# A change to a kernel

A Trainium2 kernel in raw Bass. Each change is traced through the code before it is run; then its result is given, and at the end why.

## The inputs

From the reference program:

~~~python
kernel_name = 'mk_early_fusion_d1_tok_img1024_r4_3e199c'
~~~

The reference program's inputs, by name, type and shape:

~~~text
x: float32 [32, 3, 96, 96]
txt: float32 [32, 128, 256]
L0_tok_W_lin: float32 [256, 768]
L0_tok_b_lin: float32 [256]
L0_tok_class_token: float32 [1, 1, 256]
L0_tok_position_embeddings: float32 [1, 37, 256]
L0_attn_Wq: float32 [256, 256]
L0_attn_bq: float32 [256]
L0_attn_Wk: float32 [256, 256]
L0_attn_bk: float32 [256]
L0_attn_Wv: float32 [256, 256]
L0_attn_bv: float32 [256]
L0_attn_Wp: float32 [256, 256]
L0_attn_bp: float32 [256]
L0_ffn_norm_weight: float32 [256]
L0_ffn_router_w: float32 [8, 256]
L0_ffn_router_b: float32 [8]
L0_ffn_fc1_w: float32 [8, 1024, 256]
L0_ffn_fc1_b: float32 [8, 1024]
L0_ffn_fc2_w: float32 [8, 256, 1024]
L0_ffn_fc2_b: float32 [8, 256]
~~~

## The kernel

This version passes the check below. Parts that the changes do not touch are left out, as marked.

~~~python
from contextlib import ExitStack
import numpy as np
import concourse.bass as bass
from concourse import mybir
F32 = mybir.dt.float32
F32R = mybir.dt.float32r
BF16 = mybir.dt.bfloat16
U32 = mybir.dt.uint32
I32 = mybir.dt.int32
ALU = mybir.AluOpType
ACT = mybir.ActivationFunctionType
AX = mybir.AxisListType
B, CH, IMG, PATCH = 32, 3, 96, 16
NP = (IMG // PATCH) ** 2
F = CH * PATCH * PATCH
D = 256
NTXT = 128
T = 1 + NP + NTXT
NH, HD = 16, 16
HC = 128 // HD
STEP = 4
TPAD = 168
S = TPAD // STEP * (STEP - 1)
TE = T + 1
NE, FF = 8, 1024
NTOK = B * T
CAP = NTOK // NE
# ... lines 28 to 31 left out
KD = D // 128
KFF = FF // 128
GB = 3
NG = -(-B // GB)
SEG = 128 // NE
SEGT = NTOK // SEG
A = 110
NA = CAP // A
NK = SEGT // A
NCOL = NK * NE * SEG
TPE = NK * SEG
NV = 5
HALF = CAP // 2
# ... lines 45 to 51 stand in the diff
HROWS = 112
PAIR = 2 * T
PADC = PAIR + 4
BIG0 = T - 128
SMALL = 65
SK = 28
XP = ((0, 1), (1, 4), (4, NG))
HP = ((0, 1), (1, 3), (3, 6), (6, NPAIR))
CF = {}
CB = {}
def _columns():
    f32, bf = {}, {}
    f32["ident"] = np.eye(128)
# ... lines 65 to 69 left out
    f32["same_expert"] = (p[:, None] // SEG == p[None, :] // SEG) * 1.0
    f32["earlier_seg"] = ((p[:, None] // SEG == p[None, :] // SEG) & (p[:, None] < p[None, :])) * 1.0
# ... lines 72 to 76 left out
    on_act = (i > NCAND - ONACT) * 0.5
    digits = [float(DIGIT ** (HALF_STEPS - 1 - t)) * -i + on_act for t in range(HALF_STEPS)]
    f32["cand_steps"] = np.broadcast_to(np.concatenate([d * TOP for d in digits] + digits), (128, STEPS * (NCAND + 1)))
    f32["cand_least"] = np.broadcast_to(np.where(i[1:] > NCAND - ONACT, 2.0 * CAP - NTOK, CAP), (128, NCAND))
    keys = np.array([s // (STEP - 1) * STEP + s % (STEP - 1) for s in range(S)])
    t = np.arange(T)
    m = np.where(keys[None, :] > t[:, None], NEG, 0.0)
    bf["ident_b"] = np.eye(128)
    bf["mask_big"] = np.tile(m[BIG0:, SK:], (1, 4))
    ms = np.zeros((128, NH * SK))
    ms[:BIG0] = np.tile(m[:BIG0, :SK], (1, NH))
    bf["mask_small"] = ms
    bf["iota"] = np.broadcast_to(np.arange(A), (128, A))
# ... lines 90 to 95 stand in the diff
        at = 0
        for name, a in cols.items():
            table[name] = (at, at + a.shape[1])
            at += a.shape[1]
        out.append(np.concatenate([np.asarray(a, np.float32) for a in cols.values()], axis=1).astype(dt))
    return out
def build(nc, xT, wl, h0, addrows, clsrows, minus, watt, vecs, rowv, w1, w2, const_f, const_b, out):
    ctx = ExitStack()
    with ctx:
        def sb(name, shape, dt=F32):
            return ctx.enter_context(nc.sbuf_tensor(name, shape, dt))
        def sem(name):
            return ctx.enter_context(nc.semaphore(name))
        xn_rows = nc.dram_tensor("xn_rows", (NTOK, D), F32, kind="Internal").ap()
# ... lines 110 to 117 left out
        vec_s = sb("vec_s", [128, 3 * KD + NE * KFF + KD * NE + NE * KD])
        bq_s, bk_s, bvT = [vec_s[:, i * KD:(i + 1) * KD] for i in range(3)]
        b1_s = vec_s[:, 3 * KD:3 * KD + NE * KFF].rearrange("p (e f) -> p e f", e=NE)
        rw_s = vec_s[:, 3 * KD + NE * KFF:3 * KD + NE * KFF + KD * NE].rearrange("p (k n) -> p k n", k=KD)
        b2_s = vec_s[:, 3 * KD + NE * KFF + KD * NE:].rearrange("p (e k) -> p e k", e=NE)
# ... lines 123 to 131 left out
        cnt, met = sb("cnt", [128, NCAND]), sb("met", [128, NCAND])
        digit, thr_s = sb("digit", [128, 1]), sb("thr_s", [128, 2])
        H = sb("H", [128, NT * D])
# ... lines 135 to 149 left out
        W1 = cut(H, 2, KD, FF)
        W2 = cut(H, 2, KFF, D)
        R_ARENA = sb("r_arena", [128, 8520])
        at[0] = 0
        xT_s = cut(R_ARENA, KF, B * NP)
# ... lines 155 to 164 left out
        h_raw = cut(R_ARENA, 4, HALF)
# ... lines 166 to 171 left out
        at[0] = NA * D + 4 * HALF
# ... lines 173 to 181 left out
        VAL = cut(R_ARENA, NCOL, NV + 1, dt=BF16)
# ... lines 183 to 210 left out
        xeT_hi, xeT_lo = sb("xeT_hi", [128, KD, CAP], F32R), sb("xeT_lo", [128, KD, CAP], F32R)
        W1_hi, W1_lo = sb("W1_hi", [128, KD, FF], F32R), sb("W1_lo", [128, KD, FF], F32R)
        W2_hi, W2_lo = sb("W2_hi", [128, KFF, D], F32R), sb("W2_lo", [128, KFF, D], F32R)
        hT_hi, hT_lo = sb("hT_hi", [128, KFF, CAP], F32R), sb("hT_lo", [128, KFF, CAP], F32R)
        ps_all = ctx.enter_context(nc.psum_tensor("ps_all", [128, 8, 512], F32))
        def bank(i):
            return ps_all[:, i, :]
        def v_rows(i, w, j):
            return V[:, i].rearrange("p w x -> p (w x)")[:, w * 272 - 16 * w + j * 32:w * 272 - 16 * w + j * 32 + 32]
        x_in = [sem(f"x_in{i}") for i in range(3)]
        h_in = [sem(f"h_in{i}") for i in range(4)]
        wl_in, add_in, cf_in, cb_in, w_in, vec_in, row_in = [sem(n) for n in (
            "wl_in", "add_in", "cf_in", "cb_in", "w_in", "vec_in", "row_in")]
        addend_ready = sem("addend_ready")
        cls_moved = [sem(f"cls_moved{i}") for i in range(3)]
        moved = [sem(f"moved{i}") for i in range(NPAIR)]
        emb_mm, emb_ready = sem("emb_mm"), sem("emb_ready")
        bvB_ready, bpe_done, bpe_ready = sem("bvB_ready"), sem("bpe_done"), sem("bpe_ready")
        pinit_done, minus_in, minus_set = sem("pinit_done"), sem("minus_in"), sem("minus_set")
        ln1_chain, ln1_stats, rs1_chain, rs1_ready, xn1_ready = [sem(n) for n in (
            "ln1_chain", "ln1_stats", "rs1_chain", "rs1_ready", "xn1_ready")]
        ln2_chain, ln2_stats, rs2_chain, rs2_ready, xc_ready, xn2_ready = [sem(n) for n in (
            "ln2_chain", "ln2_stats", "rs2_chain", "rs2_ready", "xc_ready", "xn2_ready")]
        bp_added, t1_done, xnT_ready, q_done, q_ready, k_done, k_ready, v_done, v_ready = [sem(n) for n in (
            "bp_added", "t1_done", "xnT_ready", "q_done", "q_ready", "k_done", "k_ready", "v_done", "v_ready")]
        q_hi_ready, k_hi_ready, rows_done, max_ready, mt_done, mT_ready = [sem(n) for n in (
            "q_hi_ready", "k_hi_ready", "rows_done", "max_ready", "mt_done", "mT_ready")]
        st_done, exp_done, causal_done, pv_done, rs_sum, yT_ready, proj_done, resid_ready = [sem(n) for n in (
            "st_done", "exp_done", "causal_done", "pv_done", "rs_sum", "yT_ready", "proj_done", "resid_ready")]
        t2_done, xn2T_ready, logit_done, logit_ready = [sem(n) for n in (
            "t2_done", "xn2T_ready", "logit_done", "logit_ready")]
        h_stored = sem("h_stored")
        qk_packed = [sem(f"qk_packed{i}") for i in range(3)]
        m_packed = [sem(f"m_packed{i}") for i in range(3)]
        passed = {eng: sem(f"passed_{n}") for n, eng in (("pool", nc.gpsimd), ("act", nc.scalar), ("dve", nc.vector),
                                                       ("pe", nc.tensor), ("sp", nc.sync))}
        xnK_ready = sem("xnK_ready")
        xn_stored = [sem("xn_stored0"), sem("xn_stored1")]
        sm_chain, sm_shift, sm_exp, probs_ready, pt_done, R_ready = [sem(n) for n in (
            "sm_chain", "sm_shift", "sm_exp", "probs_ready", "pt_done", "R_ready")]
        bits_split, cand_ready, cand_chain, digit_ready = [sem(n) for n in (
            "bits_split", "cand_ready", "cand_chain", "digit_ready")]
        cnt_ready, cnt_act, tot_done, thr_ready = [sem(n) for n in ("cnt_ready", "cnt_act", "tot_done", "thr_ready")]
# ... lines 254 to 260 stand in the diff
        vals_ready, warm_set, warm_in, slot_chain, ohw_ready, idxw_done, wslot0_ready = [sem(n) for n in (
            "vals_ready", "warm_set", "warm_in", "slot_chain", "ohw_ready", "idxw_done", "wslot0_ready")]
        w1_in, w2_in = [sem("w1_in0"), sem("w1_in1")], [sem("w2_in0"), sem("w2_in1")]
        y_evac, yt_done = sem("y_evac"), sem("yt_done")
        w1_hi_ready, w1_split, w2_hi_ready, w2_split = [sem(n) for n in (
            "w1_hi_ready", "w1_split", "w2_hi_ready", "w2_split")]
        xe_hi_ready, gelu_done = sem("xe_hi_ready"), sem("gelu_done")
        def apart(eng):
            eng.sem_inc(passed[eng], 1)
        block = ctx.enter_context(nc.Block())
        ROUNDS = range(-4, B + 2)
        @block.sync
        def _(sp):
            cols = [slice(a * GB * NP, min(B, z * GB) * NP) for a, z in XP]
            def load_x(i):
                sp.dma_start(xT_s[:, :, cols[i]], xT[:, :, cols[i]]).then_inc(x_in[i], 16)
# ... lines 277 to 289 left out
            def pack(n):
# ... lines 291 to 296 left out
                for row, src in enumerate((q_hi, q_hi, q_lo)):
                    sp.dma_start(Qp[32 * row:32 * row + 32, i, :, :].bitcast(F32), src[:, h, :, :].bitcast(F32)).then_inc(qk_packed[i], 16)
                sp.wait_ge(k_ready, n + 1)
                for row, src in enumerate((k_hi, k_lo, k_hi)):
# ... lines 301 to 303 left out
            def pack_max(n):
                sp.wait_ge(mT_ready, n + 1)
                sp.dma_start(Qp[MROW:MROW + 2, n % 3, :, :].bitcast(F32), mT[0:NH, n % 2, :].bitcast(F32))\
                  .then_inc(m_packed[n % 3], 16)
# ... lines 308 to 329 left out
            move_embedded(3)
            load_h(3)
            for b in ROUNDS:
                n, u = divmod(b, 2)
                if 0 <= b + 2 < B:
                    pack(b + 2)
                if b == -1:
                    move_embedded(4)
                    move_embedded(5)
                    sp.wait_ge(h_in[2], 16)
                    sp.wait_ge(h_in[3], 16)
                    place_cls(3, NPAIR, 2)
                    move_embedded(6)
# ... lines 343 to 352 stand in the diff
            for e in range(2):
                sp.dma_start(W1[:, e, :, :], w1[e].rearrange("(k p) f -> p k f", p=128)).then_inc(w1_in[e], 16)
                sp.dma_start(W2[:, e, :, :], w2[e].rearrange("(k p) d -> p k d", p=128)).then_inc(w2_in[e], 16)
            def weights(e, u):
                sp.wait_ge(w1_split, KD * e - KD)
                apart(sp)
                sp.dma_start(W1[:, u, :, :], w1[e].rearrange("(k p) f -> p k f", p=128)).then_inc(w1_in[u], 16)
                sp.wait_ge(w2_split, KFF * e - KFF)
                apart(sp)
                sp.dma_start(W2[:, u, :, :], w2[e].rearrange("(k p) d -> p k d", p=128)).then_inc(w2_in[u], 16)
            with sp.Fori(1, NE // 2) as it:
                for u in range(2):
                    weights(2 * it + u, u)
            sp.wait_ge(scattered, 16 * NA * NE)
        @block.gpsimd
        def _(pool):
# ... lines 369 to 376 left out
            def rstd1(n):
                pool.wait_ge(ln1_stats, RT * n + RT)
                apart(pool)
                pool.tensor_scalar(vv[0:A, :], mv[0:A, :, 1], EPS, 1.0, ALU.add, ALU.mult).then_inc(rs1_chain, 1)
                pool.wait_ge(rs1_chain, n + 1)
                apart(pool)
                pool.tensor_tensor(rs[0:A, :], vv[0:A, :], kf("minus_half")[0:A], ALU.pow).then_inc(rs1_ready, 1)
            def add_bp(n):
                pool.wait_ge(xn1_ready, RT * n + RT)
                apart(pool)
                if n == 0:
                    pool.wait_ge(bpe_ready, 1)
                    apart(pool)
                for r in range(RT):
                    pool.tensor_tensor(H4[0:A, n, r, :], H4[0:A, n, r, :], bpe[0:A, :], ALU.add).then_inc(bp_added, 1)
            def scale2(p):
                pool.wait_ge(ln2_stats, RT * p + RT)
                apart(pool)
# ... lines 395 to 397 left out
                apart(pool)
                pool.tensor_tensor(rs2[0:A, :], vv2[0:A, :], kf("minus_half")[0:A], ALU.pow).then_inc(rs2_ready, 1)
            def norm_weight(p):
                if p >= 2:
                    pool.wait_ge(xn_stored[p % 2], 16 * (p // 2))
                    apart(pool)
                    pool.wait_ge(t2_done, 2 * p - 2)
                    apart(pool)
                if p == 0:
                    pool.wait_ge(row_in, 16)
                    apart(pool)
                for r in range(RT):
                    pool.wait_ge(xc_ready, RT * p + r + 1)
                    apart(pool)
                    pool.tensor_tensor(xn2[0:A, p % 2, r, :], xc[0:A, r, :], nw_s[0:A, :], ALU.mult)\
                        .then_inc(xn2_ready, 1)
            def keep_keys(n, u):
                if u == 0:
                    pool.wait_ge(xnT_ready, 2 * n + 2)
                    apart(pool)
                if n >= 2:
                    pool.wait_ge(v_done, 2 * n + u - 3)
                    apart(pool)
# ... lines 421 to 423 left out
            def zero_future(b, g):
                pool.wait_ge(exp_done, 4 * b + g + 1)
                apart(pool)
# ... lines 427 to 429 left out
            apart(pool)
            for b in ROUNDS:
                n, u = divmod(b, 2)
                has_s = 0 <= b < B
# ... lines 434 to 461 left out
            apart(pool)
# ... lines 463 to 467 left out
            apart(pool)
            pool.indirect_dma_start(xe[0:A, 0, :], None, xn_rows, bass.IndirectOffsetOnAxis(tok[0:A, 1, 0:1], 0),
                                    bounds_check=NTOK - 1).then_inc(warm_in, 16)
            for k in range(KD):
                pool.wait_ge(w1_hi_ready, k + 1)
                apart(pool)
                pool.tensor_tensor(W1_lo[:, k, :], W1[:, 0, k, :], W1_hi[:, k, :].bitcast(F32), ALU.subtract)\
                    .then_inc(w1_split, 1)
            for f in range(KFF):
                pool.wait_ge(w2_hi_ready, f + 1)
                apart(pool)
                pool.tensor_tensor(W2_lo[:, f, :], W2[:, 0, f, :], W2_hi[:, f, :].bitcast(F32), ALU.subtract)\
                    .then_inc(w2_split, 1)
            pool.wait_ge(warm_in, 16)
            def gather(e, u):
                pool.wait_ge(tok_ready, e + 1)
                apart(pool)
# ... lines 485 to 491 stand in the diff
                    pool.wait_ge(y_ready, NA * e + a + 1)
                    apart(pool)
                    if again and a == 0:
                        pool.wait_ge(scattered, 16 * NA * e)
                        apart(pool)
                    pool.indirect_dma_start(rows_out, bass.IndirectOffsetOnAxis(tok[0:A, u, a:a + 1], 0),
                                            yw[0:A, a, :], None, bounds_check=NTOK - 1,
                                            compute_op=ALU.add).then_inc(scattered, 16)
            def regather(e, u):
                pool.wait_ge(xet_done, 4 * e)
                apart(pool)
                gather(e, u)
# ... lines 504 to 513 left out
        def _(act):
# ... lines 515 to 524 left out
            def copy_xnT(n):
                for c in range(KD):
# ... lines 527 to 530 left out
                    act.activation(xnT[:, n % 2, c, 0:PAIR], bank(7 - c)[:, 0:PAIR], ACT.Copy).then_inc(xnT_ready, 1)
            def copy_q(n):
# ... lines 533 to 535 left out
                for c in range(KD):
                    act.activation(q_hi[:, n % 2, c, :], bank(6)[:, c * TE:(c + 1) * TE], ACT.Identity,
                                   bias=bq_s[:, c:c + 1]).then_inc(q_hi_ready, 1)
            def copy_k(n):
                act.wait_ge(k_done, n + 1)
                for c in range(KD):
                    act.activation(k_hi[:, n % 2, c, :], bank(7)[:, c * S:(c + 1) * S], ACT.Identity,
                                   bias=bk_s[:, c:c + 1]).then_inc(k_hi_ready, 1)
            def copy_v(n):
# ... lines 545 to 547 left out
                act.activation(V[0:S, n % 3, :, 0:D].rearrange("p w (j x) -> p w j x", x=32)[:, :, :, 0:HD],
                               bank(6)[0:S, 0:D].rearrange("p (j w d) -> p w j d", w=2, d=HD), ACT.Copy)\
# ... lines 550 to 558 left out
            def copy_xn2T(p):
                for c in range(KD):
# ... lines 561 to 563 left out
                    act.activation(xn2T[:, c, :], bank(7 - c)[:, 0:PAIR], ACT.Copy).then_inc(xn2T_ready, 1)
# ... lines 565 to 569 left out
            for b in ROUNDS:
                n, u = divmod(b, 2)
                if 0 <= b + 2 < B:
                    copy_q(b + 2)
                if 0 <= b < B:
                    exps(b, 0)
                if 0 <= b + 2 < B:
                    copy_k(b + 2)
                if 0 <= b < B:
                    exps(b, 1)
                if 0 <= b + 2 < B:
                    copy_v(b + 2)
                if 0 <= b < B:
# ... lines 583 to 585 left out
                if 0 <= b < B:
                    exps(b, 3)
                if u == 1 and 0 <= n - 1 < NPAIR:
                    copy_xn2T(n - 1)
            act.wait_ge(sm_shift, 1)
            act.activation(L[0:A, :, :], L[0:A, :, :], ACT.Exp).then_inc(sm_exp, 1)
            act.activation(warm[:, :], kf("row"), ACT.Sign)
            steps_of = kf("cand_steps").rearrange("p (t c) -> p t c", c=NCAND + 1)
            for step in range(STEPS):
                if step % HALF_STEPS == 0:
                    act.wait_ge(R_ready, step // HALF_STEPS + 1)
                    here = steps_of[:, step]
                else:
                    act.wait_ge(cand_ready, step // HALF_STEPS * (HALF_STEPS - 1) + step % HALF_STEPS)
                    here = cand[:, step % 2]
# ... lines 601 to 628 stand in the diff
                    act.wait_ge(fc2_done, 4 * e + q + 1)
                    if e >= 1 and c == 0:
# ... lines 631 to 640 stand in the diff
                gelus(e)
                if e + 1 < NE:
                    high_W1(e + 1, (e + 1) % 2, 16 * ((e + 1) // 2) + 16)
                evacuate(e, range(0, 2))
                if e + 1 < NE:
                    high_xeT(e + 1, range(0, 2))
                evacuate(e, range(2, 3))
                if e + 1 < NE:
                    high_xeT(e + 1, range(2, 4))
                evacuate(e, range(3, 4))
        @block.tensor
        def _(pe):
            def embed(g):
                n = min(GB, B - g * GB) * NP
                for i, (a, z) in enumerate(XP):
# ... lines 656 to 698 left out
            def row_scores(n, i, free):
# ... lines 700 to 705 left out
                if i < 4:
                    rows, cols, pairs, at_row, mask = 128, S, range(2 * i, 2 * i + 2), BIG0, kb("mask_big")
                    masked = dst[0:rows, 0:4 * S].rearrange("p (h s) -> p h s", s=S)[:, :, SK:S]
                else:
                    rows, cols, pairs, at_row, mask = SMALL, SK, range(HC), 0, kb("mask_small")[0:SMALL]
# ... lines 711 to 713 left out
                for j, h in enumerate(pairs):
                    mm = pe.matmul(dst[0:rows, 2 * j * cols:2 * (j + 1) * cols].rearrange("p (w s) -> p w s", w=2),
                                   Qp[0:MROW, q, h, at_row:at_row + rows], Kp[0:MROW, q, h, :, 0:cols],
# ... lines 717 to 825 left out
            def round_of(b):
                n, u = divmod(b, 2)
                has_q, has_r, has_s = b + 2 < B, b + 1 < B, b < B
# ... lines 829 to 876 left out
            for b in range(0, B + 2):
# ... lines 878 to 880 left out
                mm = pe.transpose(bank(0)[:, r * A:(r + 1) * A], pr_t[0:A, r * 128:(r + 1) * 128], ident[0:A, 0:A])
            mm.then_inc(pt_done, 1)
            for step in range(STEPS):
                pe.wait_ge(cnt_act, ONACT * (step + 1))
                pe.wait_ge(cnt_ready, (NCAND - ONACT) * (step + 1))
                pe.matmul(bank(3)[:, 0:NCAND], kf("same_expert"), cnt[:, :], start=True, stop=True).then_inc(tot_done, 1)
            pe.wait_ge(cnt2_ready, 2)
            pe.matmul(bank(1)[:, 0:1], kf("same_expert"), tk[:, 2:3], start=True, stop=True)
            pe.matmul(bank(1)[:, 1:2], kf("earlier_seg"), tk[:, 3:4], start=True, stop=True).then_inc(off_done, 1)
            pe.wait_ge(cnt2_ready, 3)
            pe.matmul(bank(2)[:, 0:1], kf("earlier_seg"), tk[:, 5:6], start=True, stop=True).then_inc(off_done, 1)
            pe.wait_ge(slots_ready, 1)
            for k in range(NK):
# ... lines 894 to 901 stand in the diff
                mm.then_inc(idx_done, 1)
            def first_weights():
                pe.wait_ge(ohw_ready, 1)
                for i in range(TPE):
                    mm = pe.matmul(bank(4)[0:A, 0:(NV - 2) * NA], ONEB[0:A, i, :],
                                   RHW[0:A, i, :, :].rearrange("p v a -> p (v a)"),
                                   start=(i == 0), stop=(i == TPE - 1))
                mm.then_inc(idxw_done, 1)
            def slot_values(e, again):
                pe.wait_ge(oh_ready, (NK + 1) * (e + 1))
                if again:
                    pe.wait_ge(xeT_ready, 4 * e)
                for i in range(TPE):
                    mm = pe.matmul(bank(6)[0:A, 0:NV * NA], ONEB[0:A, i, :],
                                   RHS[0:A, i, :, :].rearrange("p v a -> p (v a)"),
# ... lines 917 to 952 stand in the diff
                    if j == 1:
                        pe.wait_ge(y_evac, 4 * e + c + 1)
                    elif e >= 1:
                        pe.wait_ge(y_ready, NA * (e - 1) + 5 + c)
                    cols = slice(j * HALF, (j + 1) * HALF)
                    terms = [(w, h, f) for f in range(KFF)
# ... lines 959 to 965 stand in the diff
                        mm = pe.matmul(bank(4 + c)[:, 0:HALF], w[:, f, c * 128:(c + 1) * 128], h[:, f, cols],
                                       start=(i == 0), stop=(i == len(terms) - 1))
                    mm.then_inc(fc2_done, 1)
            y_place = ((0, 0), (0, D), (1, 0), (4, 0), (4, D), (5, 0))
            def output_rows(e, tiles):
                for a in tiles:
                    at_bank, at_col = y_place[a]
                    if a % 3 == 0:
                        pe.wait_ge(y_evac, 4 * e + 2 * (a // 3) + 2)
                    for c in range(KD):
                        mm = pe.transpose(bank(at_bank)[0:A, at_col + c * 128:at_col + (c + 1) * 128],
                                          yS[:, c, a * A:(a + 1) * A], ident)
                    mm.then_inc(yt_done, 1)
            first_tokens()
# ... lines 980 to 993 stand in the diff
                fc2(e, range(2, 3))
                output_rows(e, range(0, 3))
                if e + 1 < NE:
                    expert_transposes(e + 1, range(2, 4))
                fc2(e, range(3, 4))
            output_rows(NE - 1, range(3, NA))
        @block.vector
        def _(dve):
            dve.wait_ge(add_in, 32)
            dve.tensor_tensor(add_s[0:GB * NP, 0, :], add_s[0:GB * NP, 0, :], add_s[0:GB * NP, 1, :], ALU.add)\
               .then_inc(addend_ready, 1)
            dve.tensor_tensor(cls_s[:, 0, :], cls_s[:, 0, :], cls_s[:, 1, :], ALU.add).then_inc(addend_ready, 1)
            dve.wait_ge(addend_ready, 2)
            def embedded(g):
                n = min(GB, B - g * GB) * NP
# ... lines 1009 to 1011 left out
            def stats(n, s, m, chain, ready):
                for r in range(RT):
                    dve.bn_stats(s[0:A, r, :], H4[0:A, n, r, :]).then_inc(chain, 1)
                for r in range(RT):
                    dve.wait_ge(chain, RT * n + r + 1)
                    apart(dve)
                    dve.bn_aggr(m[0:A, r, :], s[0:A, r, :]).then_inc(ready, 1)
            def normalise(n, dst, m, r, ready):
                for t in range(RT):
                    dve.tensor_scalar(dst[0:A, t, :], H4[0:A, n, t, :], m[0:A, t, 0:1], r[0:A, t:t + 1],
                                      ALU.subtract, ALU.mult).then_inc(ready, 1)
# ... lines 1023 to 1032 left out
            def ln2_stats_of(p):
                dve.wait_ge(resid_ready, RT * p + RT)
                apart(dve)
# ... lines 1036 to 1046 left out
            def low_parts(n, src, bias, hi, lo, width, hi_ready, ready):
                dve.wait_ge(hi_ready, 2 * n + 2)
                for c in range(KD):
                    ins = dve.scalar_tensor_tensor(lo[:, n % 2, c, :], src[:, c * width:(c + 1) * width],
                                                   bias[:, c:c + 1], hi[:, n % 2, c, :].bitcast(F32),
                                                   ALU.add, ALU.subtract)
# ... lines 1053 to 1082 left out
            def copy_logits(p):
                dve.wait_ge(logit_done, p + 1)
                bias = rb_s[0:A, :].rearrange("p (o e) -> p o e", o=1).to_broadcast([A, RT, NE])
                dve.tensor_tensor(L[0:A, RT * p:RT * p + RT, :],
                                  bank(7)[0:A, 0:RT * NE].rearrange("p (r e) -> p r e", r=RT), bias, ALU.add)\
                   .then_inc(logit_ready, 1)
            def round_of(b):
                n, u = divmod(b, 2)
                has_q, has_r, has_s, has_p = -2 <= b < B - 2, -1 <= b < B - 1, 0 <= b < B, 0 <= n - 1 < NPAIR
# ... lines 1092 to 1151 left out
            dve.tensor_tensor(L[0:A], L[0:A], top, ALU.subtract).then_inc(sm_shift, 1)
# ... lines 1153 to 1157 left out
            inv = SEL[0:A, 2 * NT:3 * NT].rearrange("p (s k o) -> p s k o", k=NK, o=1).to_broadcast([A, SEG, NK, NE])
            dve.tensor_tensor(pr_t[0:A, :].rearrange("p (k e s) -> p s k e", k=NK, e=NE),
                              L[0:A].rearrange("p (s k) e -> p s k e", k=NK), inv, ALU.mult).then_inc(probs_ready, 1)
# ... lines 1161 to 1168 left out
            def weight(step):
                return -float(DIGIT ** (HALF_STEPS - 1 - step % HALF_STEPS)) * (TOP if step < HALF_STEPS else 1.0)
            def search_step(step, keys):
                t = step % HALF_STEPS
                here = steps_of[:, step] if t == 0 else cand[:, step % 2]
                for c, scratch in enumerate((GT, EQ, CUM, SEL)):
                    dve.tensor_scalar(scratch[:, :], keys[:, :], here[:, 1 + c:2 + c], None, ALU.is_le,
                                      ALU.add, accum_out=cnt[:, c:c + 1]).then_inc(cnt_ready, 1)
                if step == 0:
# ... lines 1178 to 1182 left out
                elif t == 0:
                    base = steps_of[:, step + 1]
                else:
                    dve.tensor_scalar(cand_base[:, step % 2], steps_of[:, step + 1], here[:, 0:1], None, ALU.add)\
                       .then_inc(cand_chain, 1)
                    base = cand_base[:, step % 2]
                dve.wait_ge(tot_done, step + 1)
                dve.scalar_tensor_tensor(met[:, :], bank(3)[:, 0:NCAND], 1.0, kf("cand_least"), ALU.mult, ALU.is_ge,
                                         accum_out=digit[:, :]).then_inc(digit_ready, 1)
                dve.wait_ge(digit_ready, step + 1)
                if t == HALF_STEPS - 1:
                    i = step // HALF_STEPS
                    dve.scalar_tensor_tensor(thr_s[:, i:i + 1], digit[:, :], weight(step), base[:, 0:1],
                                             ALU.mult, ALU.add).then_inc(thr_ready, 1)
                    dve.wait_ge(thr_ready, i + 1)
                else:
                    if t > 0:
                        dve.wait_ge(cand_chain, step // HALF_STEPS * (HALF_STEPS - 2) + t)
                    dve.scalar_tensor_tensor(cand[:, (step + 1) % 2], digit[:, :].to_broadcast([128, NCAND + 1]),
                                             weight(step), base, ALU.mult, ALU.add).then_inc(cand_ready, 1)
                    dve.wait_ge(cand_ready, step // HALF_STEPS * (HALF_STEPS - 1) + t + 1)
            for step in range(HALF_STEPS):
                search_step(step, R)
            dve.wait_ge(bits_split, 3)
            dve.scalar_tensor_tensor(R[:, :], R[:, :], thr_s[:, 0:1], low_half[:, :], ALU.subtract, ALU.add)\
               .then_inc(R_ready, 1)
            dve.wait_ge(R_ready, 2)
            for step in range(HALF_STEPS, STEPS):
                search_step(step, R)
# ... lines 1212 to 1226 left out
            link(dve.tensor_tensor(tk[:, 4:5], tk[:, 8:9], tk[:, 7:8], ALU.subtract))
# ... lines 1228 to 1237 left out
            by_col = lambda ap: ap[0:A, :].rearrange("p (k e s) -> p k e s", k=NK, e=NE)
            vals = VAL[0:A, :, :].rearrange("p (k e s) v -> p v k e s", k=NK, e=NE)
            def slots(e):
                edges = kf("slot_edges")[0:A, :].rearrange("p (o i a) -> p o i a", o=1, i=1)\
                    .to_broadcast([A, NK, SEG, NA + 1])
                slot = by_col(pos_t)[:, :, e, :].rearrange("p k (s o) -> p k s o", o=1)\
                    .to_broadcast([A, NK, SEG, NA + 1])
                place = lambda ap: ap[0:A, :].rearrange("p (k s) -> p k s", k=NK)
                dve.tensor_tensor(GE[0:A].rearrange("p (k s) a -> p k s a", k=NK), slot, edges, ALU.is_ge)\
# ... lines 1247 to 1249 left out
                dve.tensor_tensor(INA[0:A], GE[0:A, :, 0:NA], GE[0:A, :, 1:NA + 1], ALU.subtract)\
# ... lines 1251 to 1255 left out
            def value_columns(e, dst, first, count, ready):
                inside = INA[0:A].rearrange("p (k s) a -> p k s a", k=NK)
                for v in range(count):
                    val = vals[:, first + v, :, e, :].rearrange("p k (s o) -> p k s o", o=1)\
                        .to_broadcast([A, NK, SEG, NA])
                    ins = dve.tensor_tensor(dst[0:A, :, v, :].rearrange("p (k s) a -> p k s a", k=NK), inside, val,
                                            ALU.mult)
                ins.then_inc(ready, 1)
            def one_hot_values(e):
# ... lines 1265 to 1267 left out
                value_columns(e, RHS, 0, NV, oh_ready)
            def one_hot_places(e, parts=range(NK)):
                iota = kb("iota")[0:A, :].rearrange("p (o a) -> p o a", o=1).to_broadcast([A, SEG, A])
                if e == 1:
                    dve.wait_ge(idxw_done, 1)
                for k in parts:
                    place = b_t[0:A, k * SEG:(k + 1) * SEG].rearrange("p (s o) -> p s o", o=1)\
                        .to_broadcast([A, SEG, A])
                    dve.tensor_tensor(ONEB[0:A, k * SEG:(k + 1) * SEG, :], place, iota, ALU.is_equal)\
                       .then_inc(oh_ready, 1)
            def gate_weights():
                link(dve.scalar_tensor_tensor(gate[0:A, :], pos_t[0:A, :], 0.0, pr_t[0:A, :], ALU.is_ge, ALU.mult))
                by_e = gate[0:A, :].rearrange("p (k e s) -> p k s e", k=NK, e=NE)
                link(dve.tensor_reduce(gsum[0:A, :].rearrange("p (k s) -> p k s", k=NK), by_e, AX.X, ALU.add))
                link(dve.tensor_scalar(gsum[0:A, :], gsum[0:A, :], 1e-9, None, ALU.max))
                link(dve.reciprocal(gsum[0:A, :], gsum[0:A, :]))
                inv = gsum[0:A, :].rearrange("p (k o s) -> p k o s", k=NK, o=1).to_broadcast([A, NK, NE, SEG])
                link(dve.tensor_tensor(by_col(wgt), by_col(gate), inv, ALU.mult))
                parts = VAL[0:A, :, :].rearrange("p c v -> p v c")
                for i in range(3):
                    link(dve.tensor_copy(parts[:, 2 + i], wgt[0:A, :]))
                    if i < 2:
                        link(dve.tensor_tensor(wgt[0:A, :], wgt[0:A, :], parts[:, 2 + i], ALU.subtract))
# ... lines 1291 to 1324 left out
                dve.tensor_copy(tok[0:A, u, :], tokf[0:A, u, :]).then_inc(tok_ready, 1)
            def weigh(e, u, tiles, again):
                for a in tiles:
                    at_bank, at_col = ((0, 0), (0, D), (1, 0), (4, 0), (4, D), (5, 0))[a]
                    dve.wait_ge(yt_done, NA * e + (2, 2, 3, 5, 5, 6)[a])
                    if again and a == 0:
                        dve.wait_ge(scattered, 16 * NA * e)
                    dve.tensor_scalar(yw[0:A, a, :], bank(at_bank)[0:A, at_col:at_col + D], wslot[0:A, u, a:a + 1],
                                      None, ALU.mult).then_inc(y_ready, 1)
            def low_W1(e, u, parts=range(KD)):
                for k in parts:
                    dve.wait_ge(w1_hi_ready, KD * e + k + 1)
                    dve.tensor_tensor(W1_lo[:, k, :], W1[:, u, k, :], W1_hi[:, k, :].bitcast(F32), ALU.subtract)\
# ... lines 1338 to 1380 stand in the diff
                low_xeT(e + 1, range(0, 2))
                if more:
                    one_hot_places(e + 2, range(0, 1))
                weigh(e, u, range(0, 3), again)
                low_xeT(e + 1, range(2, 4))
                if more:
                    one_hot_places(e + 2, range(1, NK))
            dve.wait_ge(h_stored, 16 * NPAIR)
            dve.wait_ge(vals_ready, 2)
            slots(0)
            value_columns(0, RHS, 0, 2, oh_ready)
            one_hot_places(0)
# ... lines 1393 to 1400 stand in the diff
            hidden(NE - 1, 1, 8 * NE, range(0, 1))
            weigh(NE - 2, 0, range(3, NA), True)
            hidden(NE - 1, 1, 8 * NE, range(1, KFF))
            dve.wait_ge(tok_chain, 4 * NE)
            weigh(NE - 1, 1, range(NA), True)
def kernel(**inputs):
    import concourse.bacc as _bacc
    from concourse.bass_utils import run_bass_kernel_spmd as _run
    a = {k: np.asarray(v) for k, v in inputs.items()}
    f4 = np.float32
    const_f, const_b = constants()
    perm = np.arange(D).reshape(HC // 2, KD, 2, HD).transpose(1, 2, 3, 0).reshape(D)
    minus = np.zeros((2, HC, 2, S), f4)
    for w in range(2):
        minus[w, :, w] = -1.0
    x = a["x"].reshape(B, CH, IMG // PATCH, PATCH, IMG // PATCH, PATCH)
    x = x.transpose(1, 3, 5, 0, 2, 4).reshape(KF, 128, B * NP).transpose(1, 0, 2)
    rows = lambda w: w.reshape(-1, 128, w.shape[-1]).transpose(1, 0, 2)
    cols = lambda v: v.reshape(-1, 128).T
    pos = a["L0_tok_position_embeddings"][0]
    h0 = np.zeros((B, T, D), f4)
# ... lines 1422 to 1427 left out
    arrays = {
# ... lines 1429 to 1436 left out
        "vecs": np.concatenate([cols(attn("bq")[perm]), cols(attn("bk")[perm]), cols(attn("bv")),
                                cols(a["L0_ffn_fc1_b"].reshape(-1)),
                                rows(a["L0_ffn_router_w"].T).reshape(128, -1), cols(a["L0_ffn_fc2_b"].reshape(-1))],
# ... lines 1440 to 1448 left out
    out = nc.dram_tensor("out", (B, T, D), F32, kind="ExternalOutput").ap()
# ... lines 1450 to 1452 left out
~~~

## The check

Each version is built for the chip and then run in the instruction-level simulator with its race detector on. The run must end, and the outputs must be finite and agree with the reference within bounds. A version can fail by a data race, a semaphore race, a deadlock, NaN or inf, wrong values, a read of memory that it has not written, or a refusal by the build. The simulator fills memory that was never written with NaN and refuses most reads of bytes that still belong to an earlier tile.

## Change 1, to the kernel above

~~~diff
--- before.py
+++ after.py
@@ -45,7 +45,7 @@
 STEPS, DIGIT, NCAND, ONACT = 10, 8, 7, 3
 HALF_STEPS = STEPS // 2
 TOP = 2.0 ** 16
-SV_AT, TOK_AT = 4, 6
+SV_AT, SV_AT_FIRST = 1, 4
 NPAIR = B // 2
 RT = 3
 NT = NPAIR * RT
@@ -90,6 +90,13 @@
     k, _, s = np.meshgrid(np.arange(NK), np.arange(NE), np.arange(SEG), indexing="ij")
     bf["tile_no"] = np.broadcast_to((s * NK + k).reshape(1, NCOL), (128, NCOL))
     return f32, bf
+def hidden_order(e):
+    if e == 0:
+        return [(f, j) for j in range(2) for f in range(KFF // 2)] + \
+               [(f, j) for f in range(KFF // 2, KFF) for j in range(2)]
+    return [(f, j) for f in range(KFF) for j in range(2)]
+def hidden_count(e, f, j):
+    return 16 * e + hidden_order(e).index((f, j)) + 1
 def constants():
     out = []
     for cols, table, dt in zip(_columns(), (CF, CB), (np.dtype("float32"), np.dtype("bfloat16"))):
@@ -254,7 +261,7 @@
         sl_chain, cnt2_ready, off_done, slots_ready, st_t_done = [sem(n) for n in (
             "sl_chain", "cnt2_ready", "off_done", "slots_ready", "st_t_done")]
         oh_ready, idx_done, tok_chain, tok_ready = [sem(n) for n in ("oh_ready", "idx_done", "tok_chain", "tok_ready")]
-        gathered = sem("gathered")
+        gathered = [sem("gathered0"), sem("gathered1")]
         xet_done, xeT_ready, fc1_done, h_ready, fc2_done, y_ready = [sem(n) for n in (
             "xet_done", "xeT_ready", "fc1_done", "h_ready", "fc2_done", "y_ready")]
         scattered = sem("scattered")
@@ -343,10 +350,10 @@
                     move_embedded(7)
                 if 0 <= b < B - 8:
                     move_embedded(b + 8)
+                if 0 <= b + 1 < B:
+                    pack_max(b + 1)
                 if u == 1 and 0 <= n - 1 < NPAIR:
                     store_h(n - 1)
-                if 0 <= b + 1 < B:
-                    pack_max(b + 1)
                 if u == 1 and 0 <= n - 1 < NPAIR:
                     store_xn(n - 1)
             sp.wait_ge(h_stored, 16 * NPAIR)
@@ -485,7 +492,7 @@
                 for a in range(NA):
                     pool.indirect_dma_start(xe[0:A, a, :], None, xn_rows,
                                             bass.IndirectOffsetOnAxis(tok[0:A, u, a:a + 1], 0),
-                                            bounds_check=NTOK - 1).then_inc(gathered, 16)
+                                            bounds_check=NTOK - 1).then_inc(gathered[a // 3], 16)
             rows_out = out.rearrange("b t d -> (b t) d")
             def scatter(e, u, again):
                 for a in range(NA):
@@ -601,28 +608,35 @@
                 for c in range(ONACT):
                     act.activation(SGN[:, c, :], R[:, :], ACT.Sign, bias=here[:, NCAND - ONACT + 1 + c:NCAND - ONACT + 2 + c],
                                    scale=-1.0, accum_out=cnt[:, NCAND - ONACT + c:NCAND - ONACT + c + 1]).then_inc(cnt_act, 1)
+                if 3 <= step < 3 + KD:
+                    k = step - 3
+                    act.wait_ge(w1_in[0], 16)
+                    act.activation(W1_hi[:, k, :], W1[:, 0, k, :], ACT.Copy).then_inc(w1_hi_ready, 1)
+                if 3 + KD <= step < 3 + KD + KFF // 2:
+                    act.wait_ge(w2_in[0], 16)
+                    for f in range(2 * (step - 3 - KD), 2 * (step - 3 - KD) + 2):
+                        act.activation(W2_hi[:, f, :], W2[:, 0, f, :], ACT.Copy).then_inc(w2_hi_ready, 1)
             def high_xeT(e, parts):
                 for i in parts:
+                    half, c = i // 2, i % 2
                     act.wait_ge(xet_done, 4 * e + i + 1)
-                    act.activation(xeT_hi[:, i // 2, (i % 2) * HALF:(i % 2 + 1) * HALF], bank(7 - i % 2)[:, 0:HALF],
+                    act.activation(xeT_hi[:, c, half * HALF:(half + 1) * HALF], bank(7 - c)[:, 0:HALF],
                                    ACT.Copy).then_inc(xe_hi_ready, 1)
             def high_W1(e, u, seen):
                 act.wait_ge(w1_in[u], seen)
                 for k in range(KD):
                     act.activation(W1_hi[:, k, :], W1[:, u, k, :], ACT.Copy).then_inc(w1_hi_ready, 1)
             def gelus(e):
-                for f in range(KFF):
-                    for j in range(2):
-                        n = 2 * f + j
-                        act.wait_ge(fc1_done, 16 * e + n + 1)
+                for n, (f, j) in enumerate(hidden_order(e)):
+                    act.wait_ge(fc1_done, 16 * e + n + 1)
+                    apart(act)
+                    if 16 * e + n >= 4:
+                        act.wait_ge(h_ready, 16 * e + n - 3)
                         apart(act)
-                        if 16 * e + n >= 4:
-                            act.wait_ge(h_ready, 16 * e + n - 3)
-                            apart(act)
-                        act.activation(hT_hi[:, f, j * HALF:(j + 1) * HALF], bank(n % 4)[:, 0:HALF], ACT.Gelu,
-                                       bias=b1_s[:, e, f:f + 1]).then_inc(gelu_done, 1)
-                        act.activation(h_raw[:, n % 4, :], bank(n % 4)[:, 0:HALF], ACT.Gelu,
-                                       bias=b1_s[:, e, f:f + 1]).then_inc(gelu_done, 1)
+                    act.activation(hT_hi[:, f, j * HALF:(j + 1) * HALF], bank(n % 4)[:, 0:HALF], ACT.Gelu,
+                                   bias=b1_s[:, e, f:f + 1]).then_inc(gelu_done, 1)
+                    act.activation(h_raw[:, n % 4, :], bank(n % 4)[:, 0:HALF], ACT.Gelu,
+                                   bias=b1_s[:, e, f:f + 1]).then_inc(gelu_done, 1)
             def evacuate(e, quarters):
                 for q in quarters:
                     j, c = q // 2, q % 2
@@ -631,10 +645,6 @@
                         act.wait_ge(yt_done, NA * (e - 1) + 3 * j + 3)
                     act.activation(yS[:, c, j * HALF:(j + 1) * HALF], bank(4 + c)[:, 0:HALF], ACT.Identity,
                                    bias=b2_s[:, e, c:c + 1]).then_inc(y_evac, 1)
-            high_W1(0, 0, 16)
-            act.wait_ge(w2_in[0], 16)
-            for f in range(KFF):
-                act.activation(W2_hi[:, f, :], W2[:, 0, f, :], ACT.Copy).then_inc(w2_hi_ready, 1)
             act.activation(warm[:, :], kf("row"), ACT.Gelu)
             high_xeT(0, range(4))
             for e in range(NE):
@@ -894,8 +904,9 @@
                 mm = pe.transpose(bank(5)[0:A, k * 128:(k + 1) * 128], POS[:, k * A:(k + 1) * A], ident)
             mm.then_inc(st_t_done, 1)
             def first_tokens():
-                pe.wait_ge(oh_ready, NK + 1)
                 for i in range(TPE):
+                    if i % SEG == 0:
+                        pe.wait_ge(oh_ready, 2 + i // SEG)
                     mm = pe.matmul(bank(6)[0:A, 0:2 * NA], ONEB[0:A, i, :],
                                    RHS[0:A, i, 0:2, :].rearrange("p v a -> p (v a)"),
                                    start=(i == 0), stop=(i == TPE - 1))
@@ -917,36 +928,37 @@
                                    start=(i == 0), stop=(i == TPE - 1))
                 mm.then_inc(idx_done, 1)
             def expert_transposes(e, parts=range(4)):
-                if 0 in parts:
-                    pe.wait_ge(gathered, 16 * NA * (e + 1))
                 for i in parts:
-                    c, half = i // 2, i % 2
+                    half, c = i // 2, i % 2
+                    if c == 0:
+                        pe.wait_ge(gathered[half], 16 * 3 * (e + 1))
                     if i == 1:
                         pe.wait_ge(tok_ready, e + 1)
                     if i >= 2:
                         pe.wait_ge(xeT_ready, 4 * e + i - 1)
                     for a in range(3):
-                        mm = pe.transpose(bank(7 - half)[:, a * A:(a + 1) * A],
+                        mm = pe.transpose(bank(7 - c)[:, a * A:(a + 1) * A],
                                           xe[0:A, 3 * half + a, c * 128:(c + 1) * 128], ident[0:A, 0:A])
                     mm.then_inc(xet_done, 1)
             def fc1(e, parts):
                 if 0 in parts:
-                    pe.wait_ge(xeT_ready, 4 * e + 4)
+                    pe.wait_ge(xeT_ready, 4 * e + 2)
                     pe.wait_ge(w1_split, KD * e + KD)
-                for f in parts:
-                    for j in range(2):
-                        n = 2 * f + j
-                        if 16 * e + n >= 4:
-                            pe.wait_ge(h_ready, 16 * e + n - 3)
-                        if e >= 1 and n < 2:
-                            pe.wait_ge(y_ready, NA * (e - 1) + 2 + n)
-                        cols = slice(j * HALF, (j + 1) * HALF)
-                        terms = [(w, x, k) for k in range(KD)
-                                 for w, x in ((W1_hi, xeT_hi), (W1_hi, xeT_lo), (W1_lo, xeT_hi))]
-                        for i, (w, x, k) in enumerate(terms):
-                            mm = pe.matmul(bank(n % 4)[:, 0:HALF], w[:, k, f * 128:(f + 1) * 128], x[:, k, cols],
-                                           start=(i == 0), stop=(i == len(terms) - 1))
-                        mm.then_inc(fc1_done, 1)
+                for n in parts:
+                    f, j = hidden_order(e)[n]
+                    if 16 * e + n >= 4:
+                        pe.wait_ge(h_ready, 16 * e + n - 3)
+                    if e >= 1 and n < 2:
+                        pe.wait_ge(y_ready, NA * (e - 1) + 2 + n)
+                    if j == 1:
+                        pe.wait_ge(xeT_ready, 4 * e + 4)
+                    cols = slice(j * HALF, (j + 1) * HALF)
+                    terms = [(w, x, k) for k in range(KD)
+                             for w, x in ((W1_hi, xeT_hi), (W1_hi, xeT_lo), (W1_lo, xeT_hi))]
+                    for i, (w, x, k) in enumerate(terms):
+                        mm = pe.matmul(bank(n % 4)[:, 0:HALF], w[:, k, f * 128:(f + 1) * 128], x[:, k, cols],
+                                       start=(i == 0), stop=(i == len(terms) - 1))
+                    mm.then_inc(fc1_done, 1)
             def fc2(e, quarters):
                 for q in quarters:
                     j, c = q // 2, q % 2
@@ -959,7 +971,7 @@
                              for w, h in ((W2_hi, hT_hi), (W2_lo, hT_hi), (W2_hi, hT_lo))]
                     for i, (w, h, f) in enumerate(terms):
                         if q == 0 and i % 3 == 0:
-                            pe.wait_ge(h_ready, 16 * e + 2 * f + 1)
+                            pe.wait_ge(h_ready, hidden_count(e, f, 0))
                             pe.wait_ge(w2_split, KFF * e + f + 1)
                         if q == 2 and i == 0:
                             pe.wait_ge(h_ready, 16 * e + 16)
@@ -980,14 +992,14 @@
             first_weights()
             expert_transposes(0)
             for e in range(NE):
-                split = KFF if e == 0 else SV_AT
-                fc1(e, range(0, 1))
+                split = 2 * (SV_AT if e else SV_AT_FIRST)
+                fc1(e, range(0, 2))
                 if e >= 1:
                     output_rows(e - 1, range(3, NA))
-                fc1(e, range(1, split))
+                fc1(e, range(2, split))
                 if e + 1 < NE:
                     slot_values(e + 1, True)
-                fc1(e, range(split, KFF))
+                fc1(e, range(split, 2 * KFF))
                 fc2(e, range(0, 2))
                 if e + 1 < NE:
                     expert_transposes(e + 1, range(0, 2))
@@ -1338,43 +1350,46 @@
                        .then_inc(w1_split, 1)
             def low_xeT(e, parts=range(4)):
                 for i in parts:
-                    at_i = (slice(None), i // 2, slice((i % 2) * HALF, (i % 2 + 1) * HALF))
+                    half, c = i // 2, i % 2
+                    at_i = (slice(None), c, slice(half * HALF, (half + 1) * HALF))
                     dve.wait_ge(xe_hi_ready, 4 * e + i + 1)
-                    dve.tensor_tensor(xeT_lo[at_i], bank(7 - i % 2)[:, 0:HALF], xeT_hi[at_i].bitcast(F32),
+                    dve.tensor_tensor(xeT_lo[at_i], bank(7 - c)[:, 0:HALF], xeT_hi[at_i].bitcast(F32),
                                       ALU.subtract).then_inc(xeT_ready, 1)
+            def low_hidden(e, parts):
+                for n in parts:
+                    f, j = hidden_order(e)[n]
+                    cols = slice(j * HALF, (j + 1) * HALF)
+                    dve.wait_ge(gelu_done, 32 * e + 2 * n + 2)
+                    dve.tensor_tensor(hT_lo[:, f, cols], h_raw[:, n % 4, :], hT_hi[:, f, cols].bitcast(F32),
+                                      ALU.subtract).then_inc(h_ready, 1)
             def hidden(e, u, seen, parts):
                 if 0 in parts:
                     dve.wait_ge(w2_in[u], seen)
                 for f in parts:
-                    if e > 0:
-                        if f == 0:
-                            dve.wait_ge(fc2_done, 4 * e)
-                        dve.tensor_copy(W2_hi[:, f, :], W2[:, u, f, :]).then_inc(w2_hi_ready, 1)
-                    for j in range(2):
-                        n = 2 * f + j
-                        cols = slice(j * HALF, (j + 1) * HALF)
-                        dve.wait_ge(gelu_done, 32 * e + 2 * n + 2)
-                        dve.tensor_tensor(hT_lo[:, f, cols], h_raw[:, n % 4, :], hT_hi[:, f, cols].bitcast(F32),
-                                          ALU.subtract).then_inc(h_ready, 1)
-                    if e == 0:
-                        continue
+                    if f == 0:
+                        dve.wait_ge(fc2_done, 4 * e)
+                    dve.tensor_copy(W2_hi[:, f, :], W2[:, u, f, :]).then_inc(w2_hi_ready, 1)
+                    low_hidden(e, range(2 * f, 2 * f + 2))
                     dve.wait_ge(w2_hi_ready, KFF * e + f + 1)
                     dve.tensor_tensor(W2_lo[:, f, :], W2[:, u, f, :], W2_hi[:, f, :].bitcast(F32), ALU.subtract)\
                        .then_inc(w2_split, 1)
             def expert(e, u, seen, more, again):
                 v = 1 - u
                 if e == 0:
-                    for k in range(NK):
-                        hidden(0, 0, seen, range(2 * k, 2 * k + 2))
-                        one_hot_places(1, range(k, k + 1))
-                    hidden(0, 0, seen, range(2 * NK, KFF))
+                    one_hot_places(1, range(0, 1))
+                    low_hidden(0, range(0, 2))
+                    one_hot_places(1, range(1, 2))
+                    low_hidden(0, range(2, 5))
+                    one_hot_places(1, range(2, 3))
+                    low_hidden(0, range(5, 2 * SV_AT_FIRST + 2))
                     tokens(1, 1, again)
+                    low_hidden(0, range(2 * SV_AT_FIRST + 2, 2 * KFF))
                 else:
                     hidden(e, u, seen, range(0, 1))
                     weigh(e - 1, v, range(3, NA), e > 1)
-                    hidden(e, u, seen, range(1, TOK_AT))
+                    hidden(e, u, seen, range(1, SV_AT + 1))
                     tokens(e + 1, v, again)
-                    hidden(e, u, seen, range(TOK_AT, KFF))
+                    hidden(e, u, seen, range(SV_AT + 1, KFF))
                 low_W1(e + 1, v)
                 if more:
                     one_hot_values(e + 2)
@@ -1393,8 +1408,9 @@
             first_token_ids()
             gate_weights()
             value_columns(0, RHW, 2, NV - 2, ohw_ready)
+            low_xeT(0, range(0, 2))
             one_hot_values(1)
-            low_xeT(0)
+            low_xeT(0, range(2, 4))
             first_slot_weights()
             for e in range(NE - 1):
                 expert(e, e % 2, 16 * (e // 2) + 16, e + 2 < NE, e > 0)
~~~

### Trace

1. Hunks in order.
   - `SV_AT, TOK_AT` becomes `SV_AT, SV_AT_FIRST = 1, 4`.
   - `hidden_order` and `hidden_count` are new.
   - `gathered` becomes two semaphores.
   - SP issues `pack_max` before `store_h`.
   - Pool increments `gathered[a // 3]`.
   - ACT makes `W1_hi` and `W2_hi` inside the search loop, and the later block goes. `high_xeT` walks (half, c), and `gelus` follows `hidden_order`.
   - PE: `first_tokens` waits per part. `expert_transposes`, `fc1`, `fc2` and the expert loop change order and waits (banks 0-7).
   - DVE: `low_xeT`, `low_hidden`, `hidden` and `expert` change. `low_xeT(0)` is split around `one_hot_values(1)`.

2. Constants. T = 165, NTOK = 5280, CAP = 660, A = 110, NA = 6, HALF = 330. SEG = 16, SEGT = 330, NK = 3, TPE = 48, KD = 2, KFF = 8. `hidden_order(0)` gives n = 0..3 as (0..3, j=0), n = 4..7 as (0..3, j=1), then f = 4..7 alternating j. All 16 pairs occur once. For e >= 1, n = 2f + j as before.

3. SP order. Could `pack_max(b + 1)` wait on something that `store_h` supplies? It waits `mT_ready`. `h_stored` is waited only after the rounds, by SP and DVE in the printed lines. In even rounds `pack_max` already ran without a `store_h` before it, so its own wait carries its ordering. `store_xn` stays last. This closes, with the body of `store_h` left out.

4. Early weight copies. At steps 3 and 4, ACT waits `w1_in[0]` at 16 and writes `W1_hi[:, 0]` and `W1_hi[:, 1]`. At steps 5..8 it waits `w2_in[0]` at 16 and writes f = 0,1 up to 6,7: eight increments. STEPS = 10, so all of them run.
   - Can the load wait on the search? SP goes from `sp.wait_ge(h_stored, 16 * NPAIR)` straight to the loads of `W1` and `W2`, with no search semaphore between. No cycle.
   - Can the refill for e = 2 meet these waits? It needs `w1_split` at KD*2 - KD = 2, hence both `W1_hi` parts, hence both ACT waits passed. `W2` likewise needs 8 splits.
   - `W1_hi` and `W2_hi` are separate `sb` tensors, so no search scratch shares them. The increments of `cnt_act` stay three per step.

5. The removed DVE wait on `w2_in[0]` for e = 0. `low_hidden(0)` reads only `h_raw` and `hT_hi`, not `W2`. Pool's `W2_lo` for e = 0 waits `w2_hi_ready`, which follows the load through ACT. In e = 1, `hidden` waits `w2_in[1]` and, at f = 0, `fc2_done` 4. That implies `fc2(0)` saw `w2_split` 8, so Pool increments are finished before DVE's begin. Closed.

6. `first_tokens`. DVE increments `oh_ready` to 1 by `value_columns(0, RHS, 0, 2, oh_ready)` and to 2, 3, 4 by the three parts of `one_hot_places(0)`. PE waits 2 at i = 0, 3 at i = 16, 4 at i = 32. Part k writes columns 16k..16k+15 of `ONEB`, exactly those read next. `one_hot_places(1)` cannot overwrite them early: it waits `idxw_done` 1, and `first_weights` follows `first_tokens` on PE, whose matmuls complete in program order.

7. Gather counts. Tiles 0..2 increment `gathered[0]` and 3..5 `gathered[1]`, 48 each per expert. PE waits `16 * 3 * (e + 1)` at i = 0 (half 0) and i = 2 (half 1). i = 1 and i = 3 read the same tiles, columns 128..255. The Trainium skill warns that DMAs sharing a semaphore can fill one another's count. Here every wait asks for the full total of that half, and `regather(e, u)` waits `xet_done` 4e, after both halves of e - 1 were transposed. No later increment can help an earlier wait.

8. Banks 6 and 7. i = 0 goes to bank 7, i = 1 to bank 6, i = 2 to 7, i = 3 to 6. i = 1 waits `tok_ready` e + 1, which protects the token values in bank 6; this guard still falls on a bank-6 transpose. i = 2 waits `xeT_ready` 4e + 1 (DVE finished i = 0), and i = 3 waits 4e + 2. ACT and DVE use bank `7 - c` in the same order, DVE behind `xe_hi_ready`. i = 0 of e + 1 follows `slot_values(e + 1, True)`, which waited `xeT_ready` 4(e + 1), so bank 7 is free.

9. `fc1` starts at `xeT_ready` 4e + 2: both c of half 0, all that j = 0 reads. At j = 1 it waits 4e + 4. For e = 0 that first occurs at n = 4, for e >= 1 at n = 1. DVE supplies the last two before `expert(0)`, or at the end of `expert(e - 1)`. New overlap: gelus of n = 0..3 may write `h_raw` while DVE runs `one_hot_values(1)`. Could they share bytes? The same call runs as `one_hot_values(e + 2)` during the expert loop and its values are consumed later, so its buffers must coexist with `h_raw`. The overlay lines are left out, but no printed line shows a clash.

10. Expert 0 order. PE runs n = 0..7, `slot_values(1)`, then n = 8..15. `fc1` n = 7 needs `h_ready` 4; DVE gives 2, then 5 from `range(2, 5)`, without needing n >= 8. `slot_values(1)` needs `oh_ready` 8: one from `one_hot_values(1)` and three parts, the last right after n = 4. Next `low_hidden(0, range(5, 10))` needs n = 8 and 9, which follow `slot_values` on PE and need `h_ready` 5 and 6. Then `tokens(1, 1, again)` reads a finished bank 6, and `range(10, 16)` ends the set. No cycle.

11. Middle trip, e = 3. `split` = 2. PE: n = 0,1, `output_rows(2, 3..5)`, nothing for `range(2, 2)`, `slot_values(4)`, n = 2..15. `slot_values(4)` needs `oh_ready` 20, the last four issued by DVE in `expert(2)`. DVE: f = 0, `weigh(2, ...)`, f = 1, `tokens(4)`, f = 2..7. f = 1 needs n = 2,3, after `slot_values(4)`; `tokens` then finds its index matmuls issued. If the left-out body of `tokens` waits for scatters of expert 2, their `y_ready` was given by the `weigh` just before it. No cycle.

12. Last trip, e = 7: no slot values; DVE's `hidden` for f = 0, `weigh`, then f = 1..7 matches PE's n = 0,1, `output_rows(6, ...)`, n = 2..15.

13. `fc2` counts. q = 0 uses j = 0 only. `hidden_count(0, f, 0)` is 1,2,3,4 for f = 0..3 and 9,11,13,15 after; q = 1 follows q = 0. q = 2 waits 16e + 16 before j = 1. `h_raw[n % 4]` and bank n % 4 are reused only after `h_ready` 16e + n - 3 on both ACT and PE. `hT_hi` of e + 1 is written after `fc1_done`, behind `fc2(e)` on PE.

14. Forecast. No printed dependency is lost, and each new early start has a matching wait. The riskiest access is `fc1` reading `xeT_hi` and `xeT_lo` with half of them ready; `if j == 1: pe.wait_ge(xeT_ready, 4 * e + 4)` closes it. The residue is the left-out bodies of `tokens`, `one_hot_values` and the arena overlays. A pass is expected.

Verdict before the run: it passes the check (chance of passing: 88 in 100).

### Result

The version passed the check. It also gave the right result on a Trainium2 chip.

## Why change 1 passed

A near version failed with a semaphore race:

~~~text
SemaphoreRace: PE (I-7977) waits for semaphore $218 gathered >= 48, which can be met by Pool (I-1736) (incremented it to 16), Pool (I-1739) (incremented it to 32), Pool (I-1742) (incremented it to 48) and also by Pool (I-1745) (incremented it to 64), Pool (I-1748) (incremented it to 80), Pool (I-1751) (incremented it to 96): on hardware the wait may pass after either.
~~~

From that version to this one:

~~~diff
--- before.py
+++ after.py
@@ -262,5 +262,5 @@
             "sl_chain", "cnt2_ready", "off_done", "slots_ready", "st_t_done")]
         oh_ready, idx_done, tok_chain, tok_ready = [sem(n) for n in ("oh_ready", "idx_done", "tok_chain", "tok_ready")]
-        gathered = sem("gathered")
+        gathered = [sem("gathered0"), sem("gathered1")]
         xet_done, xeT_ready, fc1_done, h_ready, fc2_done, y_ready = [sem(n) for n in (
             "xet_done", "xeT_ready", "fc1_done", "h_ready", "fc2_done", "y_ready")]
@@ -493,5 +493,5 @@
                     pool.indirect_dma_start(xe[0:A, a, :], None, xn_rows,
                                             bass.IndirectOffsetOnAxis(tok[0:A, u, a:a + 1], 0),
-                                            bounds_check=NTOK - 1).then_inc(gathered, 16)
+                                            bounds_check=NTOK - 1).then_inc(gathered[a // 3], 16)
             rows_out = out.rearrange("b t d -> (b t) d")
             def scatter(e, u, again):
@@ -932,5 +932,5 @@
                     half, c = i // 2, i % 2
                     if c == 0:
-                        pe.wait_ge(gathered, 16 * (NA * e + 3 * (half + 1)))
+                        pe.wait_ge(gathered[half], 16 * 3 * (e + 1))
                     if i == 1:
                         pe.wait_ge(tok_ready, e + 1)
~~~

The change lets PE transpose half 0 of an expert once tiles 0..2 are gathered, while tiles 3..5 may still be in flight. That is the place where it could most easily break. Two lines keep it right: `.then_inc(gathered[a // 3], 16)` and `pe.wait_ge(gathered[half], 16 * 3 * (e + 1))`. Each semaphore gets three increments of 16 per expert, and each wait asks for the full 48 * (e + 1), so only that half's own gathers can meet it. The next expert's gathers sit behind `pool.wait_ge(xet_done, 4 * e)`, after both waits of the expert before.

The near version kept one `gathered` and waited `16 * (NA * e + 3 * (half + 1))`, which is 48 for e = 0, half 0. Its message names that wait: Pool I-1736, I-1739 and I-1742 raise the count to 48, but I-1745, I-1748 and I-1751 raise the same semaphore, so the wait may pass on their increments. The message states the rule, and the DMA page supports it: with DMAs in flight on one semaphore, a later one's early engine completions can fill the count before an earlier one has landed. The old wait, `16 * NA * (e + 1)`, was safe because it asked for the total of all six.

The trace in hindsight. Step 7 decided it: it recounted 48 per half and per expert, cited the shared-semaphore warning, and closed it with `xet_done`. Step 9 rests partly on a guess: `h_raw = cut(R_ARENA, 4, HALF)` is printed, but the lines that place `RHS`, `GE` and `INA` are left out. Its argument from the later `one_hot_values(e + 2)` covers values that are consumed later, not scratch such as `INA`, so it does not prove that all of them are apart from `h_raw`. Step 3 rests on the left-out body of `store_h`, steps 10 and 11 on those of `tokens` and `one_hot_values`. The pass settles these doubts for the simulator, and the chip gave the right result.

To carry over. When a wait for all of a group of DMAs is split into waits for parts, check that each part has its own semaphore, or that each later DMA that adds to the count is ordered after the wait or after the DMAs that the wait counts, since otherwise a partial count on a shared semaphore does not say which DMAs landed.
